# A change to a kernel

A Trainium2 kernel in Tile for eight cores. Each change is traced through the code before it is run; then its result is given, and at the end why.

## The inputs

From the reference program:

~~~python
kernel_name = 'mk_adaln_d1_jaxref_r8_bd6605'
~~~

The reference program's inputs, by name, type and shape, before any split over the cores:

~~~text
L0_attn_x: bfloat16 [1, 1024, 512]
L0_attn_in_proj_w: bfloat16 [18560, 512]
L0_attn_conv_w: bfloat16 [10240, 1, 4]
L0_attn_conv_b: bfloat16 [10240]
L0_attn_dt_bias: bfloat16 [128]
L0_attn_A_log: bfloat16 [128]
L0_attn_D: bfloat16 [128]
L0_attn_norm_w: bfloat16 [8192]
L0_attn_out_proj_w: bfloat16 [512, 8192]
L0_ffn_weight: bfloat16 [512, 512]
L0_ffn_bias: bfloat16 [512]
L0_c: bfloat16 [1, 512]
L0_wmod: bfloat16 [512, 3072]
~~~

## The kernel

This version passes the check below. Lines that stand in the diff are not repeated here, as marked.

~~~python
from concourse import mybir
import concourse.bass as bass
BF = mybir.dt.bfloat16
F32 = mybir.dt.float32
ALU = mybir.AluOpType
AF = mybir.ActivationFunctionType
S = 1024
HID = 512
NCH = 8
CL = 128
HPC = 16
GROUPS = [list(range(8))]
PE_CONV = (6, 7, 8, 9)
G0 = 5
PE_CONV1 = (7,)
def input_shard_spec():
    ax = ("core_a", "core_b", "hbm")
    return {
        "L0_attn_dt_bias": (ax,),
        "L0_attn_A_log": (ax,),
        "L0_attn_D": (ax,),
        "L0_attn_norm_w": (ax,),
# ... lines 23 to 43 stand in the diff
    x = ins["L0_attn_x"]
    w_in = ins["L0_attn_in_proj_w"]
    conv_w = ins["L0_attn_conv_w"]
# ... lines 47 to 53 stand in the diff
    with (
        tc.sbuf_pool(name="const", bufs=1) as cp,
        tc.sbuf_pool(name="work", bufs=2) as wp,
        tc.psum_pool(name="ps", bufs=2) as pp,
    ):
        def after(inst, first):
            tc.add_manual_dep(inst.ins, first.ins.name, mybir.DependencyInfo(mybir.DependencyClass.Sync, mybir.DependencyReason.DATA), reason="load behind the gather")
        xo = cp.tile([128, HID], BF, name="xo")
        SY.dma_start(out=xo[:], in_=x[0, bass.ds(pid * 128, 128), :])
        cT = cp.tile([128, 4], BF, name="cT")
        A.dma_start(out=cT[:], in_=ins["L0_c"].rearrange("o (k p) -> p (o k)", p=128))
        wm = cp.tile([128, 4, 384], BF, name="wm")
        A.dma_start(out=wm[:], in_=wmod.rearrange("(k p) c -> p k c", p=128))
        wraw = cp.tile([128, 18, HID], BF, name="wraw")
        wdt = cp.tile([16, HID], BF, name="wdt")
        SY.dma_start(out=wraw[:, 0, :], in_=w_in[bass.ds(pid * 128 + 16384, 128), :])
        SY.dma_start(out=wraw[:, 1, :], in_=w_in[bass.ds(pid * 128 + 17408, 128), :])
        SY.dma_start(out=wdt[:], in_=w_in[bass.ds(pid * 16 + 18432, 16), :])
        for i in range(2):
            SY.dma_start(out=wraw[:, 2 + 4 * i:6 + 4 * i, :], in_=w_in[bass.ds(pid * 1024 + (8192 + 512 * i), 512), :].rearrange("(t p) d -> p t d", p=128))
        ident = cp.tile([128, 128], BF, name="ident")
        P.memset(ident[:], 1.0)
        P.affine_select(out=ident[:], in_=ident[:], pattern=[[1, 128]], compare_op=ALU.is_equal, fill=0.0, base=0, channel_multiplier=-1)
        mhalf = cp.tile([128, 8], F32, name="mhalf")
        V.memset(mhalf[:], -0.5)
        epst = cp.tile([128, 1], F32, name="epst")
        V.memset(epst[:], 1e-5)
        ones = cp.tile([128, 128], BF, name="ones")
        V.memset(ones[:], 1.0)
        A.preload_act_table_set("natural_log_exp_and_others")
        cw = cp.tile([128, 10, 4], BF, name="cw")
        cb = cp.tile([128, 10], BF, name="cb")
        dtb = cp.tile([128, HPC], BF, name="dtb")
        alog = cp.tile([128, HPC], BF, name="alog")
        P.dma_start(out=cw[:, 0:1, :], in_=conv_w[bass.ds(pid * 128 + 8192, 128), :, :].rearrange("p a k -> p a k"))
        P.dma_start(out=cw[:, 1:2, :], in_=conv_w[bass.ds(pid * 128 + 9216, 128), :, :].rearrange("p a k -> p a k"))
        P.dma_start(out=cw[:, 2:10, :], in_=conv_w[bass.ds(pid * 1024, 1024), :, :].rearrange("(t p) a k -> p t (a k)", p=128))
        SY.dma_start(out=dtb[:], in_=ins["L0_attn_dt_bias"][:].unsqueeze(0).broadcast_to([128, HPC]))
        SY.dma_start(out=alog[:], in_=ins["L0_attn_A_log"][:].unsqueeze(0).broadcast_to([128, HPC]))
        tri = cp.tile([128, 128], BF, name="tri")
        P.memset(tri[:], 1.0)
        P.affine_select(out=tri[:], in_=tri[:], pattern=[[1, 128]], compare_op=ALU.is_ge, fill=0.0, base=0, channel_multiplier=-1)
        ut = cp.tile([128, 128], BF, name="ut")
        P.memset(ut[:], 1.0)
        P.affine_select(out=ut[:], in_=ut[:], pattern=[[-1, 128]], compare_op=ALU.is_gt, fill=0.0, base=0, channel_multiplier=1)
        halo = cp.tile([128, 10, 4], BF, name="halo")
        P.memset(halo[:], 0.0)
        wT = cp.tile([128, 4, 18, 128], BF, name="wT")
        hT = cp.tile([128, NCH, 4, CL], BF, name="hT")
        modv = cp.tile([128, 8, 3], F32, name="modv")
        mod = modv[:].rearrange("p r c -> p (r c)")
        evac = [0]
        def w_tile(t, tag="tp", dve=False):
            tp = pp.tile([128, 512], BF, name="tp", tag=tag)
            for k in range(4):
                T.transpose(tp[:, k * 128:(k + 1) * 128], wraw[:, t, k * 128:(k + 1) * 128], ident[:])
            evac[0] += 1
            if dve or evac[0] % 2:
# ... lines 112 to 118 stand in the diff
            V.bn_aggr(mv1[:], st1[:])
            ce = cp.tile([128, 4], F32, name="ce")
            A.activation(ce[:], cT[:], AF.Exp, scale=-1.0)
            lnv = cp.tile([128, 1], F32, name="lnv")
            A.activation(lnv[:], mv1[:, 1:2], AF.Ln, bias=epst[:])
            rs1 = cp.tile([128, 1], F32, name="rs1")
            A.activation(rs1[:], lnv[:], AF.Exp, scale=-0.5)
            csf = cp.tile([128, 4], F32, name="csf")
            V.tensor_scalar(ce[:], ce[:], 1.0, None, ALU.add)
            V.reciprocal(ce[:], ce[:])
            V.tensor_tensor(csf[:], cT[:], ce[:], ALU.mult)
            cs = cp.tile([128, 4, 2], BF, name="cs")
            V.tensor_copy(cs[:, :, 0], csf[:])
            V.tensor_tensor(cs[:, :, 1], csf[:], cs[:, :, 0], ALU.subtract)
            xn1 = cp.tile([128, HID], BF, name="xn1")
            V.tensor_scalar(xn1[:], xo[:], mv1[:, 0:1], rs1[:], ALU.subtract, ALU.mult)
            with tc.collective(replica_groups=GROUPS, shared_outs=[hT[:], modv[:]], sems=2) as cc:
                tp = pp.tile([128, 512], BF, name="tp", tag="tp")
                for k in range(4):
                    T.transpose(tp[:, k * 128:(k + 1) * 128], xn1[:, k * 128:(k + 1) * 128], ident[:])
                hs = cp.tile([128, 4, CL], BF, name="hs")
                hcopy = V.tensor_copy(hs[:].rearrange("p k t -> p (k t)"), tp[:])
                inc = cc.remote_dma_broadcast_einops(hT[:], hs[:], remote_sem=cc.sems[1], repeat="R p k t -> S p R k t")
                cc.wait_inc(cc.sems[1], inc, acquire=[hT[:]])
# ... lines 143 to 154 stand in the diff
            dd = cp.tile([128, 8], BF, name="dd")
            dv = ins["L0_attn_D"][:].rearrange("(t two) -> two t", two=2)
            for i in range(2):
                after(SY.dma_start(out=dd[i * 64:(i + 1) * 64, :], in_=dv[i:i + 1, :].broadcast_to([64, 8])), hcopy)
            woraw = cp.tile([128, 4, 1024], BF, name="woraw")
            after(SY.dma_start(out=woraw[:], in_=w_out.rearrange("(t p) i -> p t i", p=128)), hcopy)
            nw = cp.tile([128, 8], BF, name="nw")
            after(SY.dma_start(out=nw[:], in_=ins["L0_attn_norm_w"][:].rearrange("(t p) -> p t", p=128)), hcopy)
            for i in range(2):
                after(SY.dma_start(out=wraw[:, 10 + 4 * i:14 + 4 * i, :], in_=w_in[bass.ds(pid * 1024 + 512 * i, 512), :].rearrange("(t p) d -> p t d", p=128)), hcopy)
            wfraw = cp.tile([128, 4, HID], BF, name="wfraw")
            after(SY.dma_start(out=wfraw[:], in_=ins["L0_ffn_weight"].rearrange("(t p) i -> p t i", p=128)), hcopy)
            fbias = cp.tile([128, 4], BF, name="fbias")
            after(SY.dma_start(out=fbias[:], in_=ins["L0_ffn_bias"][:].rearrange("(t p) -> p t", p=128)), hcopy)
            xown = [cp.tile([16 * G0, HID], BF, name="xown0"), cp.tile([128 - 16 * G0, HID], BF, name="xown1")]
            for z in range(NCH):
                g_, zz = (0, z) if z < G0 else (1, z - G0)
                after(SY.dma_start(out=xown[g_][16 * zz:16 * zz + 16, :], in_=x[0, bass.ds(pid * 16 + 128 * z, 16), :]), hcopy)
            for t in range(2):
                w_tile(t)
            wdT = cp.tile([128, 4, 16], BF, name="wdT")
            tp = pp.tile([128, 512], BF, name="tp", tag="tp")
            for k in range(4):
                T.transpose(tp[:, k * 16:(k + 1) * 16], wdt[:, k * 128:(k + 1) * 128], ident[0:16, 0:16])
            V.tensor_copy(wdT[:].rearrange("p k c -> p (k c)"), tp[:, 0:64])
            eal = cp.tile([128, HPC], F32, name="eal")
            for t in range(2, 10):
                w_tile(t, ("dp", "tp")[t % 2])
                if t == 3:
                    A.activation(eal[:], alog[:], AF.Exp)
            V.tensor_scalar(mod[:, 4:8], mod[:, 4:8], 1.0, None, ALU.add)
            for k in range(4):
                V.tensor_scalar(hT[:, 0:4, k, :], hT[:, 0:4, k, :], mod[:, 4 + k:5 + k], mod[:, k:k + 1], ALU.mult, ALU.add)
            for k in range(4):
                if k < 2:
                    mod_done = V.tensor_scalar(hT[:, 4:8, k, :], hT[:, 4:8, k, :], mod[:, 4 + k:5 + k], mod[:, k:k + 1], ALU.mult, ALU.add)
                else:
                    A.activation(hT[:, 4:8, k, :], hT[:, 4:8, k, :], AF.Identity, scale=mod[:, 4 + k:5 + k], bias=mod[:, k:k + 1])
# ... lines 193 to 200 stand in the diff
            A.activation(za[:], zt[:], AF.Abs)
            A.activation(za[:], za[:], AF.Exp, scale=-1.0)
            A.activation(za[:], za[:], AF.Ln, bias=1.0)
            dt = cp.tile([128, NCH, HPC], F32, name="dt")
            V.scalar_tensor_tensor(dt[:], zt[:], 0.0, za[:], ALU.max, ALU.add)
# ... lines 206 to 234 stand in the diff
            if hf == 0:
                V.tensor_copy(halo[:, t, :], u[:, 512:516])
            return u
        def conv_dve(t, u):
            pr = wp.tile([128, 4, 512], BF, name="pr", bufs=1)
            for q in range(4):
# ... lines 241 to 247 stand in the diff
            for q in range(4):
                T.matmul(ps[:], lhsT=dgw[:, PE_CONV.index(t), q, :], rhs=u[:, 1 + q:513 + q], start=(q == 0), stop=(q == 3))
# ... lines 250 to 446 stand in the diff
                    for o in range(4):
                        T.transpose(tp[:, o * 128:(o + 1) * 128], wfraw[:, o, i * 128:(i + 1) * 128], ident[:])
                    A.copy(wfT[:, i, :], tp[:])
            def ffn_bias():
                sbs = cp.tile([128, 4, 2], BF, name="sbs")
                V.tensor_copy(sbs[:, :, 0], mod[:, 12:16])
                V.tensor_tensor(sbs[:, :, 1], mod[:, 12:16], sbs[:, :, 0], ALU.subtract)
# ... lines 454 to 461 stand in the diff
                V.tensor_tensor(gbb[:], gg[:, 1, :], fbias[:], ALU.mult)
                V.tensor_tensor(gbb[:], gbb[:], bsum[:], ALU.add)
# ... lines 464 to 505 stand in the diff
            def finish(i, z0, G, cc):
                M = 16 * G
                fo = (fin, fin1)[i]
                fp = pp.tile([M, 512], F32, name="fp", tag="yp")
                T.matmul(fp[:], lhsT=ones[:, 0:M], rhs=diagb[:].rearrange("p o c -> p (o c)"), start=True, stop=False)
                acc = pp.tile([M, 512], F32, name="acc", tag="ip")
                T.matmul(acc[:], lhsT=ident[0:M, 0:M], rhs=xown[i][:], start=True, stop=False)
                for zz in range(G):
                    T.matmul(acc[:], lhsT=sel[:, 80 - 16 * zz:80 - 16 * zz + M], rhs=recv[:, z0 + zz, :], start=False, stop=(zz == G - 1))
                st2 = wp.tile([M, 6], F32, name="st2")
                mv2 = wp.tile([M, 2], F32, name="mv2")
                V.bn_stats(st2[:], acc[:])
                V.bn_aggr(mv2[:], st2[:])
                lv2 = wp.tile([M, 1], F32, name="lv2")
                rs2 = wp.tile([M, 1], F32, name="rs2")
                A.activation(lv2[:], mv2[:, 1:2], AF.Ln, bias=epst[0:M, :])
                A.activation(rs2[:], lv2[:], AF.Exp, scale=-0.5)
                x2 = wp.tile([M, HID], F32, name="x2", tag=("x2", "pr")[i], bufs=1)
                xn2 = wp.tile([M, HID], BF, name="xn2", tag=("xn2", "u")[i], bufs=(1, 6)[i])
                V.tensor_scalar(xn2[:], acc[:], mv2[:, 0:1], rs2[:], ALU.subtract, ALU.mult)
                A.copy(x2[:], acc[:])
                h2 = wp.tile([128, 4, M], BF, name="h2", tag=("h2", "u")[i], bufs=(1, 6)[i])
                tp = pp.tile([128, 4, M], BF, name="tp", tag="tp")
                for k in range(4):
                    T.transpose(tp[:, k, :], xn2[:, k * 128:(k + 1) * 128], ident[0:M, 0:M])
                V.tensor_copy(h2[:], tp[:])
                for k in range(4):
                    T.matmul(fp[:], lhsT=h2[:, k, :], rhs=wfT[:, k, :], start=False, stop=(k == 3))
                res = wp.tile([M, HID], BF, name="res", tag=("res", "u")[i], bufs=(1, 6)[i])
                V.tensor_tensor(res[:], fp[:], x2[:], ALU.add)
                inc = cc.remote_dma_broadcast_einops(fo[:], res[:], remote_sem=cc.sems[2 * i + 1], repeat="R p f -> S p R f")
                cc.wait_inc(cc.sems[2 * i + 1], inc, acquire=[fo[:]])
                for zz in range(G):
                    q = (SY, A)[zz % 2] if i == 1 else SY
# ... lines 540 to 559 stand in the diff
~~~

## The check

Each version is built for the chip and then run in the instruction-level simulator with its race detector on. The run must end, and the outputs must be finite and agree with the reference within bounds. A version can fail by a data race, a semaphore race, a deadlock, NaN or inf, wrong values, a read of memory that it has not written, or a refusal by the build. The simulator fills memory that was never written with NaN and refuses most reads of bytes that still belong to an earlier tile. Tile gives a tile its slot at its first write; tiles of one tag take their slots in the order in which the code first writes them, while other ready work may be reordered; a deadlock over slots is found when the kernel is built.

## Change 1, to the kernel above

~~~diff
--- before.py
+++ after.py
@@ -23,21 +23,6 @@
         "L0_attn_out_proj_w": (None, ax),
         "L0_wmod": (None, ax),
     }
-class _Group:
-    def __init__(self, tc):
-        self.tc = tc
-        self.last = {}
-    def chain(self, key, inst):
-        self.mm(key, inst, True)
-    def mm(self, key, inst, first):
-        if first and key in self.last:
-            self.tc.add_manual_dep(
-                inst.ins,
-                self.last[key],
-                mybir.DependencyInfo(mybir.DependencyClass.NoSync, mybir.DependencyReason.SCHED_ONLY),
-                reason="psum group order",
-            )
-        self.last[key] = inst.ins.name
 def kernel(tc, ins, outs):
     nc = tc.nc
     out = outs[0]
@@ -47,7 +32,6 @@
     conv_b = ins["L0_attn_conv_b"]
     w_out = ins["L0_attn_out_proj_w"]
     wmod = ins["L0_wmod"]
-    grp = _Group(tc)
     V, A, P, T, SY = nc.vector, nc.scalar, nc.gpsimd, nc.tensor, nc.sync
     ACT_ENG, DVE_ENG = mybir.EngineType.Activation, mybir.EngineType.DVE
     pid = nc.partition_id()
@@ -112,7 +96,7 @@
                 V.tensor_copy(wT[:, :, t, :], tp[:].rearrange("p (k e) -> p k e", k=4))
             else:
                 A.copy(wT[:, :, t, :], tp[:].rearrange("p (k e) -> p k e", k=4))
-        with tc.manual_schedule(engines={ACT_ENG, DVE_ENG, mybir.EngineType.SP, mybir.EngineType.PE}):
+        with tc.manual_schedule(engines={ACT_ENG, DVE_ENG, mybir.EngineType.SP, mybir.EngineType.PE, mybir.EngineType.Pool}):
             st1 = cp.tile([128, 6], F32, name="st1")
             mv1 = cp.tile([128, 2], F32, name="mv1")
             V.bn_stats(st1[:], xo[:])
@@ -143,12 +127,17 @@
                 mps = pp.tile([128, 3, 2], F32, name="mps", tag="yp")
                 for v in range(3):
                     for k in range(4):
-                        m = T.matmul(mps[:, v, :], lhsT=wm[:, k, v * 128:(v + 1) * 128], rhs=cs[:, k, :], start=(k == 0), stop=(k == 3))
-                        grp.mm("mps", m, k == 0)
+                        T.matmul(mps[:, v, :], lhsT=wm[:, k, v * 128:(v + 1) * 128], rhs=cs[:, k, :], start=(k == 0), stop=(k == 3))
                 mown = cp.tile([128, 3], F32, name="mown")
                 V.tensor_reduce(mown[:], mps[:], axis=mybir.AxisListType.X, op=ALU.add)
                 inc = cc.remote_dma_broadcast_einops(modv[:], mown[:], remote_sem=cc.sems[0], repeat="R p v -> S p R v")
                 cc.wait_inc(cc.sems[0], inc, acquire=[modv[:]])
+            cwf = cp.tile([128, 10, 4], F32, name="cwf")
+            P.tensor_copy(cwf[:], cw[:])
+            dgw = cp.tile([128, len(PE_CONV), 4, 128], BF, name="dgw")
+            for n, t in enumerate(PE_CONV):
+                for q in range(4):
+                    P.tensor_scalar(dgw[:, n, q, :], ident[:], cwf[:, t, q:q + 1], None, ALU.mult)
             after(SY.dma_start(out=cb[:, 0:1], in_=conv_b[bass.ds(pid * 128 + 8192, 128)].rearrange("(p a) -> p a", a=1)), hcopy)
             SY.dma_start(out=cb[:, 1:2], in_=conv_b[bass.ds(pid * 128 + 9216, 128)].rearrange("(p a) -> p a", a=1))
             SY.dma_start(out=cb[:, 2:10], in_=conv_b[bass.ds(pid * 1024, 1024)].rearrange("(t p) -> p t", p=128))
@@ -193,8 +182,7 @@
             dps = pp.tile([128, NCH, HPC], F32, name="dps", tag="yp")
             for z in range(NCH):
                 for k in range(4):
-                    m = T.matmul(dps[:, z, :], lhsT=hT[:, z, k, :], rhs=wdT[:, k, :], start=(k == 0), stop=(k == 3))
-                    grp.mm("dps", m, k == 0)
+                    T.matmul(dps[:, z, :], lhsT=hT[:, z, k, :], rhs=wdT[:, k, :], start=(k == 0), stop=(k == 3))
             zt = cp.tile([128, NCH, HPC], F32, name="zt")
             V.tensor_tensor(zt[:], dps[:], dtb[:].unsqueeze(1).broadcast_to([128, NCH, HPC]), ALU.add)
             za = cp.tile([128, NCH, HPC], F32, name="za")
@@ -206,29 +194,18 @@
             V.tensor_scalar(dt[:], dt[:], 100.0, 0.0, ALU.min, ALU.max)
             av = cp.tile([128, NCH, HPC], BF, name="av")
             V.scalar_tensor_tensor(av[:], dt[:], -1.0, eal[:].unsqueeze(1).broadcast_to([128, NCH, HPC]), ALU.mult, ALU.mult)
-        sps = pp.tile([128, 3, 128], F32, name="sps", tag="yp")
-        for i, l in enumerate((ut, tri, ones)):
-            m = T.matmul(sps[:, i, :], lhsT=l[:], rhs=av[:].rearrange("p z h -> p (z h)"), start=True, stop=True)
-            grp.mm("sps", m, True)
         dec = cp.tile([128, 3, NCH, HPC], F32, name="dec")
-        cwf = cp.tile([128, 10, 4], F32, name="cwf")
-        dgw = cp.tile([128, len(PE_CONV), 4, 128], BF, name="dgw")
-        with tc.issue_after(mod_done.ins):
-            V.tensor_copy(cwf[:], cw[:])
         cbf = cp.tile([128, 10], F32, name="cbf")
         xs = cp.tile([128, 10, S], BF, name="xs")
         sg = cp.tile([128, 8, S], BF, name="sg")
-        last_mm = [None]
-        last_conv = [None]
         def in_proj_mm(t, hf):
             ps = pp.tile([128, 4, CL], F32, name="ips", tag="ip")
             for k in range(4):
-                last_mm[0] = T.matmul(ps[:], lhsT=wT[:, k, t, :], rhs=hT[:, 4 * hf:4 * hf + 4, k, :], start=(k == 0), stop=(k == 3))
+                T.matmul(ps[:], lhsT=wT[:, k, t, :], rhs=hT[:, 4 * hf:4 * hf + 4, k, :], start=(k == 0), stop=(k == 3))
             return ps[:].rearrange("p a b -> p (a b)")
-        def gate(j, hf):
-            A.activation(sg[:, j, hf * 512:(hf + 1) * 512], in_proj_mm(10 + j, hf), AF.Silu)
-        def conv_u(t, hf):
-            ps = in_proj_mm(t, hf)
+        def gate(j, hf, ps):
+            A.activation(sg[:, j, hf * 512:(hf + 1) * 512], ps, AF.Silu)
+        def conv_u(t, hf, ps):
             u = wp.tile([128, 516], BF, name="u", bufs=6)
             V.tensor_copy(u[:, 0:4], halo[:, t, :])
             A.copy(u[:, 4:516], ps)
@@ -241,7 +218,7 @@
                 V.tensor_scalar(pr[:, q, :], u[:, 1 + q:513 + q], cwf[:, t, q:q + 1], None, ALU.mult)
             V.tensor_tensor(pr[:, 0:2, :], pr[:, 0:2, :], pr[:, 2:4, :], ALU.add)
             co = wp.tile([128, 512], BF, name="co", bufs=6)
-            last_conv[0] = V.tensor_tensor(co[:], pr[:, 0, :], pr[:, 1, :], ALU.add)
+            V.tensor_tensor(co[:], pr[:, 0, :], pr[:, 1, :], ALU.add)
             return co
         def conv_pe(t, u, tag):
             ps = pp.tile([128, 512], F32, name="cps", tag=tag)
@@ -250,197 +227,247 @@
             return ps
         def conv_silu(t, hf, co):
             A.activation(xs[:, t, hf * 512:(hf + 1) * 512], co[:], AF.Silu, bias=cbf[:, t:t + 1])
-        ems = {}
-        ras = {}
-        def ra_mul(z):
+        ems, ras, sv = {}, {}, {z: {} for z in range(NCH)}
+        def RA(z):
             ra = wp.tile([128, HPC, 128], BF, name="ra", bufs=3)
             P.tensor_tensor(ra[:], av[:, z, :].unsqueeze(2).broadcast_to([128, HPC, 128]), tri[:].unsqueeze(1).broadcast_to([128, HPC, 128]), ALU.mult)
             ras[z] = ra
-        def decay_matrix(z):
+        def DF(z):
             em = wp.tile([128, HPC, 128], BF, name="em", bufs=4)
             for q in range(4):
                 dp = pp.tile([128, 512], F32, name="dp", tag="dp")
                 T.matmul(dp[:], lhsT=ut[:], rhs=ras[z][:, q * 4:(q + 1) * 4, :].rearrange("p h l -> p (h l)"), start=True, stop=True)
                 A.activation(em[:, q * 4:(q + 1) * 4, :].rearrange("p h l -> p (h l)"), dp[:], AF.Exp)
             ems[z] = em
-        woT = cp.tile([128, 8, HID], BF, name="woT")
-        sv = {}
-        def stage_a(z):
-            cs_ = slice(z * 128, (z + 1) * 128)
+        def tok(z):
+            return slice(z * 128, (z + 1) * 128)
+        def TR(z):
             xdt = wp.tile([128, HPC, 64], BF, name="xdt")
             for q in range(2):
                 tp = pp.tile([128, 512], BF, name="tp", tag="tp")
                 for i in range(4):
-                    T.transpose(tp[:, i * 128:(i + 1) * 128], xs[:, 2 + 4 * q + i, cs_], ident[:])
+                    T.transpose(tp[:, i * 128:(i + 1) * 128], xs[:, 2 + 4 * q + i, tok(z)], ident[:])
                 V.tensor_tensor(xdt[:, 8 * q:8 * q + 8, :], tp[:].rearrange("p (h c) -> p h c", h=8), dt[:, z, 8 * q:8 * q + 8].unsqueeze(2).broadcast_to([128, 8, 64]), ALU.mult)
-            sv[z] = {"xdt": xdt}
+            sv[z]["xdt"] = xdt
             if z < NCH - 1:
                 tp = pp.tile([128, 512], BF, name="tp", tag="tp")
-                T.transpose(tp[:, 0:128], xs[:, 0, cs_], ident[:])
+                T.transpose(tp[:, 0:128], xs[:, 0, tok(z)], ident[:])
                 btok = wp.tile([128, 128], BF, name="btok")
-                A.copy(btok[:], tp[:, 0:128])
+                V.tensor_copy(btok[:], tp[:, 0:128])
                 xdec = wp.tile([128, HPC, 64], BF, name="xdec")
                 P.tensor_tensor(xdec[:], xdt[:], dec[:, 0, z, :].unsqueeze(2).broadcast_to([128, HPC, 64]), ALU.mult)
                 sv[z].update(btok=btok, xdec=xdec)
-        def stage_m(z):
-            cs_ = slice(z * 128, (z + 1) * 128)
+        def CBM(z):
             em = ems[z]
             cbp = pp.tile([128, 128], F32, name="cbp", tag="tp")
-            T.matmul(cbp[:], lhsT=xs[:, 0, cs_], rhs=xs[:, 1, cs_], start=True, stop=True)
+            T.matmul(cbp[:], lhsT=xs[:, 0, tok(z)], rhs=xs[:, 1, tok(z)], start=True, stop=True)
             cbm = wp.tile([128, 128], BF, name="cbm")
             V.tensor_tensor(cbm[:], cbp[:], tri[:], ALU.mult)
             V.tensor_tensor(em[:], em[:], cbm[:].unsqueeze(1).broadcast_to([128, HPC, 128]), ALU.mult)
-        def stage_b(z):
-            cs_ = slice(z * 128, (z + 1) * 128)
-            st_prev = sv[z - 1]["st"] if z else None
-            if z > 0:
-                tl = wp.tile([128, HPC, 64], BF, name="tl")
-                for q in range(2):
-                    yo = pp.tile([128, 512], F32, name="dp", tag="dp")
-                    T.matmul(yo[:], lhsT=xs[:, 1, cs_], rhs=st_prev[:, q * 512:(q + 1) * 512], start=True, stop=True)
-                    V.tensor_tensor(tl[:, 8 * q:8 * q + 8, :], yo[:].rearrange("p (h c) -> p h c", h=8), dec[:, 1, z, 8 * q:8 * q + 8].unsqueeze(2).broadcast_to([128, 8, 64]), ALU.mult)
-                sv[z]["tl"] = tl
-            if z < NCH - 1:
-                st = wp.tile([128, 1024], BF, name="st")
+        def YO(z):
+            st_prev = sv[z - 1]["st"]
+            tl = wp.tile([128, HPC, 64], BF, name="tl")
+            for q in range(2):
+                yo = pp.tile([128, 512], F32, name="dp", tag="dp")
+                T.matmul(yo[:], lhsT=xs[:, 1, tok(z)], rhs=st_prev[:, q * 512:(q + 1) * 512], start=True, stop=True)
+                V.tensor_tensor(tl[:, 8 * q:8 * q + 8, :], yo[:].rearrange("p (h c) -> p h c", h=8), dec[:, 1, z, 8 * q:8 * q + 8].unsqueeze(2).broadcast_to([128, 8, 64]), ALU.mult)
+            sv[z]["tl"] = tl
+        def STD(z):
+            if 0 < z < NCH - 1:
+                std = wp.tile([128, HPC, 64], F32, name="std", bufs=1)
+                P.tensor_tensor(std[:], sv[z - 1]["st"][:].rearrange("p (h c) -> p h c", h=HPC), dec[:, 2, z, :].unsqueeze(2).broadcast_to([128, HPC, 64]), ALU.mult)
+                sv[z]["std"] = std
+        def SP(z):
+            if z == NCH - 1:
+                return
+            st = wp.tile([128, 1024], BF, name="st")
+            for q in range(2):
+                sp = pp.tile([128, 512], F32, name="dp", tag="dp")
+                T.matmul(sp[:], lhsT=sv[z]["btok"][:], rhs=sv[z]["xdec"][:, 8 * q:8 * q + 8, :].rearrange("p h c -> p (h c)"), start=True, stop=True)
                 if z > 0:
-                    std = wp.tile([128, HPC, 64], F32, name="std", bufs=1)
-                    P.tensor_tensor(std[:], st_prev[:].rearrange("p (h c) -> p h c", h=HPC), dec[:, 2, z, :].unsqueeze(2).broadcast_to([128, HPC, 64]), ALU.mult)
-                for q in range(2):
-                    sp = pp.tile([128, 512], F32, name="dp", tag="dp")
-                    T.matmul(sp[:], lhsT=sv[z]["btok"][:], rhs=sv[z]["xdec"][:, 8 * q:8 * q + 8, :].rearrange("p h c -> p (h c)"), start=True, stop=True)
-                    if z > 0:
-                        V.tensor_tensor(st[:, q * 512:(q + 1) * 512], std[:, 8 * q:8 * q + 8, :].rearrange("p h c -> p (h c)"), sp[:], ALU.add)
-                    else:
-                        V.tensor_copy(st[:, q * 512:(q + 1) * 512], sp[:])
-                sv[z]["st"] = st
-        def stage_c(z):
-            cs_ = slice(z * 128, (z + 1) * 128)
+                    V.tensor_tensor(st[:, q * 512:(q + 1) * 512], sv[z]["std"][:, 8 * q:8 * q + 8, :].rearrange("p h c -> p (h c)"), sp[:], ALU.add)
+                else:
+                    V.tensor_copy(st[:, q * 512:(q + 1) * 512], sp[:])
+            sv[z]["st"] = st
+        def C(z):
             em, xdt, tl = ems[z], sv[z]["xdt"], sv[z].get("tl")
             g = wp.tile([128, 8, 128], BF, name="g")
+            yps = [pp.tile([128, 4, 128], F32, name="yp", tag="yp") for q in range(2)]
             for q in range(2):
-                yp = pp.tile([128, 4, 128], F32, name="yp", tag="yp")
-                key = ("yp", z, q)
                 for i in range(4):
-                    grp.chain(key, T.matmul(yp[:, i, :], lhsT=diagD[:, 4 * q + i, :], rhs=xs[:, 2 + 4 * q + i, cs_], start=(i == 0), stop=False))
-                if tl is not None:
-                    for i in range(4):
-                        j = 4 * q + i
-                        grp.chain(key, T.matmul(yp[:, i, :], lhsT=tl[:, 2 * j:2 * j + 2, :].rearrange("p h c -> p (h c)"), rhs=ident[:], start=False, stop=False))
+                    T.matmul(yps[q][:, i, :], lhsT=diagD[:, 4 * q + i, :], rhs=xs[:, 2 + 4 * q + i, tok(z)], start=(i == 0), stop=False)
+            if tl is not None:
+                for j in range(8):
+                    T.matmul(yps[j // 4][:, j % 4, :], lhsT=tl[:, 2 * j:2 * j + 2, :].rearrange("p h c -> p (h c)"), rhs=ident[:], start=False, stop=False)
+            for q in range(2):
                 for h in range(8):
                     i, e = h // 2, h % 2
-                    grp.chain(key, T.matmul(yp[64 * e:64 * e + 64, i, :], lhsT=xdt[:, 8 * q + h, :], rhs=em[:, 8 * q + h, :], start=False, stop=(h >= 6)))
-                gi = V.tensor_tensor(g[:, 4 * q:4 * q + 4, :], yp[:], sg[:, 4 * q:4 * q + 4, cs_], ALU.mult)
-            sv[z].update(g=g, gi=gi)
-        def square(z):
+                    T.matmul(yps[q][64 * e:64 * e + 64, i, :], lhsT=xdt[:, 8 * q + h, :], rhs=em[:, 8 * q + h, :], start=False, stop=(h >= 6))
+                V.tensor_tensor(g[:, 4 * q:4 * q + 4, :], yps[q][:], sg[:, 4 * q:4 * q + 4, tok(z)], ALU.mult)
+            sv[z]["g"] = g
+        def SQ(z):
             g2 = wp.tile([128, 8, 128], BF, name="g2", bufs=1)
-            for q in range(2 if z == NCH - 1 else 1):
-                sl = slice(4 * q, 4 * q + 4) if z == NCH - 1 else slice(0, 8)
+            n = 2 if z == NCH - 1 else 1
+            for q in range(n):
+                sl = slice(8 // n * q, 8 // n * (q + 1))
                 A.activation(g2[:, sl, :], sv[z]["g"][:, sl, :], AF.Square)
             sv[z]["g2"] = g2
-        def stage_d(z):
-            g, g2 = sv[z]["g"], sv[z]["g2"]
+        def OP(z):
             op = pp.tile([128, 512], F32, name="op", tag="ip")
             for j in range(8):
-                T.matmul(op[:], lhsT=g[:, j, :], rhs=woT[:, j, :], start=(j == 0), stop=(j == 7))
+                T.matmul(op[:], lhsT=sv[z]["g"][:, j, :], rhs=woT[:, j, :], start=(j == 0), stop=(j == 7))
+            sv[z]["op"] = op
+        def SS(z):
             ssq = pp.tile([128, 1], F32, name="ssq", tag="tp")
             for j in range(8):
-                mm = T.matmul(ssq[:], lhsT=g2[:, j, :], rhs=ones[:, 0:1], start=(j == 0), stop=(j == 7))
+                T.matmul(ssq[:], lhsT=sv[z]["g2"][:, j, :], rhs=ones[:, 0:1], start=(j == 0), stop=(j == 7))
             vs = wp.tile([128, 1], F32, name="vs")
             rs = wp.tile([128, 1], F32, name="rs")
-            if z < 4:
+            if z < 3:
                 V.tensor_scalar(vs[:], ssq[:], 1.0 / 1024, 1e-5, ALU.mult, ALU.add)
                 P.tensor_tensor(rs[:], vs[:], mhalf[:, 0:1], ALU.pow)
             else:
                 A.activation(vs[:], ssq[:], AF.Ln, scale=1.0 / 1024, bias=epst[:])
                 A.activation(rs[:], vs[:], AF.Exp, scale=-0.5)
-            A.activation(send[:, z, :], op[:], AF.Copy, scale=rs[:])
-            return mm
-        with tc.manual_schedule(engines={ACT_ENG, mybir.EngineType.Pool}):
+            A.activation(send[:, z, :], sv[z]["op"][:], AF.Copy, scale=rs[:])
+        woT = cp.tile([128, 8, HID], BF, name="woT")
+        nwf = cp.tile([128, 8], F32, name="nwf")
+        ddf = cp.tile([128, 8], F32, name="ddf")
+        diagD = cp.tile([128, 8, 128], BF, name="diagD")
+        gg = cp.tile([128, 2, 4], F32, name="gg")
+        gsg = cp.tile([128, 4], F32, name="gsg")
+        with tc.manual_schedule(engines={ACT_ENG, DVE_ENG, mybir.EngineType.PE, mybir.EngineType.Pool}):
             us, cos = {}, {}
+            sps = pp.tile([128, 3, 128], F32, name="sps", tag="yp")
             for t in range(10):
-                us[t] = conv_u(t, 0)
+                us[t] = conv_u(t, 0, in_proj_mm(t, 0))
                 if t == 1:
+                    for i, l in enumerate((ut, tri, ones)):
+                        T.matmul(sps[:, i, :], lhsT=l[:], rhs=av[:].rearrange("p z h -> p (z h)"), start=True, stop=True)
                     A.activation(dec[:].rearrange("p a z h -> p a (z h)"), sps[:], AF.Exp)
-                    ra_mul(0)
-                    ra_mul(1)
-                    ra_mul(2)
+                    RA(0)
+                    RA(1)
+                    RA(2)
                 if t not in PE_CONV:
                     cos[t] = conv_dve(t, us[t])
-                if t == 2:
-                    with tc.issue_after(last_conv[0].ins):
-                        V.tensor_copy(cbf[:], cb[:])
-                        for n, c in enumerate(PE_CONV):
-                            for q in range(4):
-                                V.tensor_scalar(dgw[:, n, q, :], ident[:], cwf[:, c, q:q + 1], None, ALU.mult)
                 if t == 7:
-                    decay_matrix(0)
-                    ra_mul(3)
-            nwf = cp.tile([128, 8], F32, name="nwf")
-            ddf = cp.tile([128, 8], F32, name="ddf")
-            diagD = cp.tile([128, 8, 128], BF, name="diagD")
-            gg = cp.tile([128, 2, 4], F32, name="gg")
-            gsg = cp.tile([128, 4], F32, name="gsg")
-            behind = last_mm[0].ins
+                    DF(0)
+            V.tensor_copy(cbf[:], cb[:])
+            P.tensor_copy(ddf[:], dd[:])
+            for j in range(8):
+                P.tensor_scalar(diagD[:, j, :], ident[:], ddf[:, j:j + 1], None, ALU.mult)
+            P.tensor_copy(nwf[:], nw[:])
+            P.tensor_scalar(mod[:, 16:20], mod[:, 16:20], 1.0, None, ALU.add)
+            for i, v in enumerate((2, 5)):
+                mv = mod[:, 4 * v:4 * v + 4]
+                V.tensor_scalar(gg[:, i, :], mv, -1.0, None, ALU.mult)
+                V.tensor_tensor(gg[:, i, :], gg[:, i, :], mv, ALU.max)
+                V.tensor_scalar(gg[:, i, :], gg[:, i, :], 0.25, None, ALU.max)
+                V.tensor_scalar(gsg[:], mv, 0.0, 2.0, ALU.is_ge, ALU.mult)
+                V.tensor_scalar(gsg[:], gsg[:], -1.0, None, ALU.add)
+                V.tensor_tensor(gg[:, i, :], gg[:, i, :], gsg[:], ALU.mult)
+            DF(1)
+            w = 10
             for t in (0, 1, 6, 2, 7, 3, 8, 4, 9, 5):
                 if t in PE_CONV:
                     cos[t] = conv_pe(t, us[t], "yp")
+                    for i in range(2):
+                        w_tile(w, dve=True)
+                        w += 1
                 conv_silu(t, 0, cos[t])
             pend = []
             def flush(n):
                 while len(pend) > n:
                     conv_silu(*pend.pop(0))
-            def do(kind, t):
+            def ev(kind, t, ps):
                 if kind == "x":
-                    u1 = conv_u(t, 1)
-                    pend.append((t, 1, conv_pe(t, u1, "ip") if t in PE_CONV1 else conv_dve(t, u1)))
-                elif kind == "h":
-                    gate(t, 0)
+                    u1 = conv_u(t, 1, ps)
+                    pend.append((t, 1, conv_pe(t, u1, "dp") if t in PE_CONV1 else conv_dve(t, u1)))
                 else:
-                    gate(t, 1)
-            conv_end = last_conv[0].ins
-            stage_a(0)
-            stage_m(0)
+                    gate(t, 0 if kind == "h" else 1, ps)
+            def mm(kind, t):
+                return in_proj_mm(t if kind == "x" else 10 + t, 0 if kind == "h" else 1)
+            def do(*items):
+                for kind, t in items:
+                    ev(kind, t, mm(kind, t))
+                    flush(2)
+            do(("h", 0), ("h", 1))
+            TR(0)
+            CBM(0)
+            do(("h", 2), ("h", 3))
             for o in range(4):
                 A.activation(wfraw[:, o, :], wfraw[:, o, :], AF.Sign)
-            with tc.issue_after(conv_end):
-                V.tensor_copy(ddf[:], dd[:])
-                for j in range(8):
-                    V.tensor_scalar(diagD[:, j, :], ident[:], ddf[:, j:j + 1], None, ALU.mult)
-            with tc.issue_after(behind):
-                for t in range(10, 18):
-                    w_tile(t, dve=True)
-            for kind, t in [("h", 0), ("h", 1), ("h", 2), ("x", 0), ("h", 3), ("h", 4), ("x", 1), ("h", 5), ("h", 6), ("h", 7)]:
-                do(kind, t)
-                if t == 2:
-                    stage_b(0)
-            with tc.issue_after(conv_end):
-                V.tensor_copy(nwf[:], nw[:])
-                V.tensor_scalar(mod[:, 16:20], mod[:, 16:20], 1.0, None, ALU.add)
-                for i, v in enumerate((2, 5)):
-                    mv = mod[:, 4 * v:4 * v + 4]
-                    V.tensor_scalar(gg[:, i, :], mv, -1.0, None, ALU.mult)
-                    V.tensor_tensor(gg[:, i, :], gg[:, i, :], mv, ALU.max)
-                    V.tensor_scalar(gg[:, i, :], gg[:, i, :], 0.25, None, ALU.max)
-                    V.tensor_scalar(gsg[:], mv, 0.0, 2.0, ALU.is_ge, ALU.mult)
-                    V.tensor_scalar(gsg[:], gsg[:], -1.0, None, ALU.add)
-                    V.tensor_tensor(gg[:, i, :], gg[:, i, :], gsg[:], ALU.mult)
-                for o in range(4):
-                    V.tensor_scalar(woraw[:, o, :], woraw[:, o, :], gg[:, 0, o:o + 1], None, ALU.mult)
+            for o in range(4):
+                V.tensor_scalar(woraw[:, o, :], woraw[:, o, :], gg[:, 0, o:o + 1], None, ALU.mult)
+            do(("x", 0), ("h", 4))
+            SP(0)
+            do(("h", 5))
             for j in range(8):
                 tp = pp.tile([128, 512], BF, name="tp", tag="tp")
                 for o in range(4):
                     T.transpose(tp[:, o * 128:(o + 1) * 128], woraw[:, o, j * 128:(j + 1) * 128], ident[:])
                 V.tensor_scalar(woT[:, j, :], tp[:], nwf[:, j:j + 1], None, ALU.mult)
+                if j == 3:
+                    do(("h", 6))
+            do(("x", 1), ("h", 7))
+            RA(3)
+            RA(4)
             send = cp.tile([128, NCH, HID], BF, name="send", tag="wraw")
-            work = [
-                [("x", 2), ("g", 0), ("x", 3), ("g", 1), ("x", 4), ("g", 2)],
-                [("x", 5), ("g", 3), ("x", 6), ("g", 4), ("x", 7), ("g", 5)],
-                [("x", 8), ("g", 6), ("x", 9), ("g", 7)],
-                [],
-            ]
             wfT = cp.tile([128, 4, HID], BF, name="wfT")
             diagb = cp.tile([128, 4, 128], BF, name="diagb")
             sel = cp.tile([128, 176], BF, name="sel")
+            for z in range(4):
+                C(z)
+                STD(z + 1)
+                TR(z + 1)
+                YO(z + 1)
+                SQ(z)
+                if z == 0:
+                    do(("x", 2), ("g", 0))
+                    CBM(1)
+                    do(("g", 1))
+                    OP(0)
+                    SS(0)
+                    do(("x", 3), ("g", 2))
+                    SP(1)
+                    do(("x", 4))
+                elif z == 1:
+                    flush(0)
+                    DF(2)
+                    OP(1)
+                    DF(3)
+                    CBM(2)
+                    p0 = mm("x", 5)
+                    DF(4)
+                    RA(5)
+                    SS(1)
+                    ev("x", 5, p0)
+                    SP(2)
+                    do(("x", 6), ("g", 3), ("g", 4))
+                elif z == 2:
+                    do(("x", 7), ("g", 5))
+                    CBM(3)
+                    OP(2)
+                    do(("x", 8))
+                    SS(2)
+                    do(("g", 6), ("x", 9))
+                    SP(3)
+                    do(("g", 7))
+                    flush(0)
+                    RA(6)
+                else:
+                    CBM(4)
+                    A.preload_act_table_set("natural_log_exp_and_others")
+                    DF(5)
+                    OP(3)
+                    RA(7)
+                    for o in range(4):
+                        V.tensor_scalar(wfraw[:, o, :], wfraw[:, o, :], gg[:, 1, o:o + 1], None, ALU.mult)
+                    SS(3)
+                    SP(4)
+            recv = cp.tile([128, NCH, HID], BF, name="recv", tag="woraw")
+            fin = cp.tile([16 * G0, NCH, HID], BF, name="fin", tag="wT")
+            fin1 = cp.tile([128 - 16 * G0, NCH, HID], BF, name="fin1", tag="hT")
             def ffn_weights():
                 for i in range(4):
                     tp = pp.tile([128, 512], BF, name="tp", tag="tp")
@@ -454,8 +481,7 @@
                 bps = pp.tile([128, 4, 2], F32, name="bps", tag="tp")
                 for o in range(4):
                     for i in range(4):
-                        m = T.matmul(bps[:, o, :], lhsT=wfT[:, i, o * 128:(o + 1) * 128], rhs=sbs[:, i, :], start=(i == 0), stop=(i == 3))
-                        grp.mm("bps", m, i == 0)
+                        T.matmul(bps[:, o, :], lhsT=wfT[:, i, o * 128:(o + 1) * 128], rhs=sbs[:, i, :], start=(i == 0), stop=(i == 3))
                 gbb = cp.tile([128, 4], F32, name="gbb")
                 bsum = cp.tile([128, 4], F32, name="bsum")
                 V.tensor_reduce(bsum[:], bps[:], axis=mybir.AxisListType.X, op=ALU.add)
@@ -464,42 +490,10 @@
                 for o in range(4):
                     V.tensor_scalar(diagb[:, o, :], ident[:], gbb[:, o:o + 1], None, ALU.mult)
                 for i in range(4):
-                    P.tensor_scalar(wfT[:, i, :], wfT[:, i, :], mod[:, 16 + i:17 + i], None, ALU.mult)
+                    V.tensor_scalar(wfT[:, i, :], wfT[:, i, :], mod[:, 16 + i:17 + i], None, ALU.mult)
                 V.memset(sel[:], 0.0)
                 with nc.allow_low_precision("one-hot"):
                     V.tensor_reduce(sel[:, 80:96], ident[:].rearrange("p (r t) -> p t r", t=16), axis=mybir.AxisListType.X, op=ALU.add)
-            for o in range(4):
-                P.tensor_scalar(wfraw[:, o, :], wfraw[:, o, :], gg[:, 1, o:o + 1], None, ALU.mult)
-            for z in range(4):
-                stage_c(z)
-                stage_a(z + 1)
-                if z == 0:
-                    decay_matrix(1)
-                    decay_matrix(2)
-                    decay_matrix(3)
-                if z == 3:
-                    A.preload_act_table_set("natural_log_exp_and_others")
-                    decay_matrix(4)
-                    ra_mul(7)
-                    decay_matrix(5)
-                square(z)
-                stage_m(z + 1)
-                for kind, t in work[z]:
-                    do(kind, t)
-                    flush(2)
-                if z == 1:
-                    ffn_weights()
-                if z == 2:
-                    flush(0)
-                stage_b(z + 1)
-                stage_d(z)
-                if z < 3:
-                    ra_mul(4 + z)
-            with tc.issue_after(sv[3]["gi"].ins):
-                ffn_bias()
-            recv = cp.tile([128, NCH, HID], BF, name="recv", tag="woraw")
-            fin = cp.tile([16 * G0, NCH, HID], BF, name="fin", tag="wT")
-            fin1 = cp.tile([128 - 16 * G0, NCH, HID], BF, name="fin1", tag="hT")
             def exchange(i, z0, G, cc):
                 inc = cc.remote_dma_broadcast_einops(recv[:, z0:z0 + G, :], send[:, z0:z0 + G, :], remote_sem=cc.sems[2 * i], rearrange="R (S t) z F -> S (R t) z F", sizes={"t": 16})
                 cc.wait_inc(cc.sems[2 * i], inc, acquire=[recv[:, z0:z0 + G, :]])
@@ -540,20 +534,28 @@
                     q.dma_start(out=out[0, (z0 + zz) * 128:(z0 + zz + 1) * 128, :].rearrange("(r t) f -> t r f", t=16), in_=fo[16 * zz:16 * zz + 16, :, :])
             with tc.collective(replica_groups=GROUPS, shared_outs=[recv[:], fin[:], fin1[:]], sems=4) as cc:
                 for z in range(4, 8):
-                    stage_c(z)
+                    C(z)
                     if z < 7:
-                        stage_a(z + 1)
-                    if z < 6:
-                        decay_matrix(z + 2)
-                    square(z)
-                    if z < 7:
-                        stage_m(z + 1)
-                        stage_b(z + 1)
-                    mm = stage_d(z)
+                        STD(z + 1)
+                        TR(z + 1)
+                        YO(z + 1)
+                        SQ(z)
+                        CBM(z + 1)
+                        OP(z)
+                        if z < 6:
+                            DF(z + 2)
+                        SS(z)
+                        SP(z + 1)
+                    else:
+                        SQ(z)
+                        OP(z)
+                        SS(z)
                     if z == 4:
                         exchange(0, 0, G0, cc)
+                        ffn_weights()
+                    if z == 5:
+                        ffn_bias()
                     if z == 6:
-                        with tc.issue_after(mm.ins):
-                            finish(0, 0, G0, cc)
+                        finish(0, 0, G0, cc)
                 exchange(1, G0, NCH - G0, cc)
                 finish(1, G0, NCH - G0, cc)
~~~

### Trace

1. Hunks in order.
 - `_Group`, `grp` and every `grp.mm`/`grp.chain` go. They ordered PSUM groups in mps, dps, sps, bps and yp.
 - The first manual block adds Pool. `cwf` and `dgw` move into it, on Pool.
 - `sps` moves into the second block, at `t == 1`.
 - `in_proj_mm` is split from its evacuation (`gate`, `conv_u` take `ps`).
 - The stages become RA, DF, TR, CBM, YO, STD, SP, C, SQ, OP, SS.
 - The second manual block now fixes ACT, DVE, PE and Pool. The second-half PE conv goes to tag `dp`.
 - diagD, nwf, gg, w_tile 10..17, wfraw scaling, `ffn_weights` and `ffn_bias` get new places. The wfT scaling goes from Pool to DVE. `SS` changes method at z = 3.

2. Do the removed chain edges leave PSUM groups unordered? On trn2 a matmul with `first_mm` clears the written-bits of a whole 2 KiB bank over the quadrants it writes, as the Trainium skill's PSUM page states, so interleaved groups would lose sums. mps and dps lie in the first block, which lists `mybir.EngineType.PE`. sps, yp and bps lie in the second, which lists it too. Code order for mps is v=0 k=0..3, then v=1, then v=2, so each group ends before the next start. The edges are replaced by the PE lists.

3. Is `C` still one legal group per bank? For q=0, the diagD matmul i=0 has start=True over 128 partitions, clearing all four quadrants. i=1..3 find clear bits and overwrite columns 128..511. q=1 does the same in the other yp tile. The tl matmuls add, and the M=64 ones add at partitions 0 and 64. Both yp slots are in use, and the DVE multiply reads each after its h loop. No start falls between, so the sums hold.

4. Pool operands: `P.tensor_copy(cwf[:], cw[:])`, dgw, ddf, diagD, nwf, xdec and std all have SBUF operands. PSUM reads (`btok`, `vs`, `st`) are on DVE or ACT. GpSimd never meets PSUM. cw is written by the three `P.dma_start` calls, ident by Pool at the top. dd and nw come from SY loads issued before these reads. The new operands have writers.

5. With four engines in code order, a slot deadlock needs a tile whose last reader or writer stands, in code, at or after the first write of the tile that takes its slot. So the main tags are walked.
 - `u`, 6 slots: us0..us5 are read by conv_dve inside the loop, us6..us9 take slots 0..3 and live to `conv_pe`. x0 takes slot 4. Clear.
 - `co`, 6 slots: exactly cos 0..5 live through the first loop, freed by `conv_silu` before x0. Later pend holds at most three.

6. `ra` (3) and `em` (4). RA(0..2) at t=1. RA(3) needs ra0, read by DF(0) at t=7. RA(4) needs ra1, read by DF(1) before the conv loop. RA(5) follows DF(2) in z=1; RA(6) at the end of z=2 follows DF(3); RA(7) in z=3 follows DF(4). em4 takes em0: DF(4) in z=1 comes after C(0). em5 is after C(1), em6 in z=4 after C(2), em7 in z=5 after C(3). No slot is wanted early.

7. Does each CBM meet a finished decay? CBM(1) follows DF(1); CBM(2) follows DF(2) in z=1; CBM(3) in z=2 follows DF(3); CBM(4) in z=3 follows DF(4); CBM(5) in z=4 follows DF(5); CBM(6) and CBM(7) follow DF(6) and DF(7) of the iteration before. Each C(z) comes an iteration after CBM(z), or after the early CBM(0).

8. Tag `dp` with the long-lived conv tile: x7 in z=2 writes cps in a dp slot and puts it on pend. State before: z=1 began with `flush(0)`, then x5 and x6 gave [5,6]. x7 gives [5,6,7], flushed to [6,7]. x8 leaves [7,8]. x9 flushes 7, leaving [8,9]. Between x7 and that flush stand CBM(3) (tp), OP(2) (ip), SS(2) (tp) and in_proj (ip). The next dp users are the two of SP(3), after the flush. The suspected cycle does not arise.

9. Tag `ip`: in z=1, OP(1) holds one slot and `p0 = mm("x", 5)` the other. DF(4) and RA(5) use no ip. SS(1) reads op, then `ev("x", 5, p0)` reads p0, then x6 allocates. In z=2, OP(2) and x8 hold both; SS(2) frees op before g6. In `finish(0)`, acc follows SS(6). Two slots suffice everywhere.

10. Tags `tp` and `yp`: each tp tile is evacuated before two more are written; the nested `do(("h", 6))` uses ip only. cps in yp is read by the `conv_silu` just after. fp of `finish(0)` is read by `res` before C(7) asks for both yp slots.

11. Two-slot and one-slot work tiles. std (1): STD(1) in z=0 reads st0 from the early SP(0), and SP(1) reads std before STD(2). st2 takes st0's slot after YO(1) and STD(1). xdt2 is written in z=1 after C(0). xdec(2) follows SP(0). g2 (1): SS(0) precedes SQ(1), and so on to SS(6) before SQ(7). All ordered forward.

12. Are values present at first read? C(0) needs sg half 0: h0..h7 are all done before the z loop. It needs diagD, made on Pool after the first loop. TR(4), YO(4), CBM(4) need xs half 1: z=2 ends with `flush(0)` after x9. C(4) needs sg half 1: g7 is in z=2. Gates read wT 10..17: four PE convs times two `w_tile` give 10..17. cbf is copied before the first `conv_silu`. woT precedes OP(0).

13. Reused storage: send (tag wraw) is first written in SS(0), after w_tile 17. recv takes woraw after the transposes. fin and fin1 take wT and hT, last read by g7 in z=2. The collective opens after z=3, so its outputs are free by then. Every tile in the diff existed before, so space does not grow.

14. FFN tail: wfraw is signed, scaled in z=3, transposed at z=4, and bps reads unscaled wfT at z=5. DVE then scales it by mod[:,16:20], incremented on Pool earlier. diagb and sel are ready before `finish(0)` at z=6.

15. Cross-core order: exchange 0, finish 0, exchange 1, finish 1, on sems 0, 1, 2, 3, as before. exchange 0 sends z=0..4, after SS(4). In-order PE waiting on recv in `finish(0)` depends only on the peers' SS(0..4) and earlier, so no core waits on work behind its own wait. How the builder places `wait_inc` is not printed; the Trainium skill does not say.

16. Weighing: no fault was followed to a failure. The riskiest new access is the x7 conv tile in tag `dp`, closed by the flush in `do(("g", 6), ("x", 9))` ahead of `SP(3)`. The forecast is a pass, with some doubt left for unprinted builder behaviour.

Verdict before the run: it passes the check (chance of passing: 86 in 100).

### Result

The version passed the check.

## Why change 1 passed

A near version deadlocked:

~~~text
concourse.bass_interp.DeadlockException: Deadlock detected!
Tile ips_1288 (needed by I-1289, InstMatmult from kernel.py::204) is waiting for a slot of tag 'ip' of pool 'ps' (bufs=2); all of that tag's slots are held by cps_1262, op_1279.
If the tiles on a line above must be live at the same time, raise bufs= for their tag or give some of them another tag.
Core 0, ins I-1290, InstMatmult from kernel.py::204 deadlocked waiting for instruction I-1289, InstMatmult from kernel.py::204 to start in instruction I-1290
Core 0, ins I-1291, InstMatmult from kernel.py::204 deadlocked waiting for instruction I-1290, InstMatmult from kernel.py::204 to start in instruction I-1291
[cut]
~~~

From that version to this one:

~~~diff
--- before.py
+++ after.py
@@ -383,5 +383,5 @@
                 if kind == "x":
                     u1 = conv_u(t, 1, ps)
-                    pend.append((t, 1, conv_pe(t, u1, "ip") if t in PE_CONV1 else conv_dve(t, u1)))
+                    pend.append((t, 1, conv_pe(t, u1, "dp") if t in PE_CONV1 else conv_dve(t, u1)))
                 else:
                     gate(t, 0 if kind == "h" else 1, ps)
~~~

The place that could most easily have broken is tag `ip` (bufs=2) in z = 2. `do(("x", 7), ("g", 5))` appends x7's conv tile to `pend`, which becomes [6, 7] after `flush(2)`. x8 leaves [7, 8]; only x9's `flush(2)` lets `conv_silu` read x7's tile. In between, `OP(2)` puts `op` in `ip`, read only in `SS(2)`, which stands after `do(("x", 8))`.

With `conv_pe(t, u1, "ip")`, the two held slots are therefore the conv tile and `op` when x8's projection needs a third. The message says exactly this: `ips_1288` waits for `ip`, "held by cps_1262, op_1279". The waiter is x8's tile: `ips` is the name that `in_proj_mm` gives its tile, and x8's is the only projection between `OP(2)` and `SS(2)`. PE and ACT are both fixed in code order, so `SS(2)`'s matmuls and x7's `conv_silu` stand behind the blocked work. The rule comes from the code and the message: a tag cannot hold more live tiles than its bufs.

With `"dp"`, x8 takes the second `ip` slot. The next `dp` tiles are `SP(3)`'s, after x9's flush.

The earlier passing kernel also used `"ip"`, but `stage_d` wrote and evacuated `op` in one call, with no projection between, and its second block did not fix PE.

The trace in hindsight. Steps 8 and 9 decided it: step 8 follows x7's tile on `pend` to x9's flush, and step 9 finds "OP(2) and x8 hold both" slots of `ip`, the very count that the near version exceeds by one.

The `pend` lists recount as [5, 6], [6, 7], [7, 8], [8, 9].

Step 15 left `wait_inc` open. By the tool's rule it only declares a count and holds no engine as this kernel calls it; later accesses of the buffers in `acquire=` wait. That supports its conclusion that no core waits behind its own wait. The pass settles the doubt about builder slots in this version; a chip run is not run.

To carry over. When a stage is split so that a PSUM tile is written before and read after another projection, on engines fixed in code order, count the live tiles of that tag at each first write, including those parked in a pending list.
